# A change to a kernel

A Trainium2 kernel in raw Bass. Each change is traced through the code before it is run; then its result is given, and at the end why.

## The inputs

From the reference program:

~~~python
kernel_name = 'mk_conv_preact_d2_conv_nhwc768_r2_3e757d'
~~~

The reference program's inputs, by name, type and shape:

~~~text
x: float32 [4, 32, 32, 384]
L0_conv_in_proj_w: float32 [384, 384]
L0_conv_conv_w: float32 [192, 1, 3, 3]
L0_conv_conv_b: float32 [192]
L0_conv_x_proj_w: float32 [4, 56, 192]
L0_conv_dt_projs_w: float32 [4, 192, 24]
L0_conv_dt_projs_b: float32 [4, 192]
L0_conv_A_logs: float32 [768, 16]
L0_conv_Ds: float32 [768]
L0_conv_out_norm_g: float32 [192]
L0_conv_out_norm_b: float32 [192]
L0_conv_out_proj_w: float32 [384, 192]
L1_conv_router_w: float32 [4, 384]
L1_conv_router_b: float32 [4]
L1_conv_fc1_w: float32 [4, 96, 384]
L1_conv_fc1_b: float32 [4, 96]
L1_conv_fc2_w: float32 [4, 384, 96]
L1_conv_fc2_b: float32 [4, 384]
~~~

## The kernel

This version passes the check below. Parts that the changes do not touch are left out, as marked.

~~~python
from contextlib import ExitStack
import concourse.bass as bass
from concourse import mybir
F32 = mybir.dt.float32
BF16 = mybir.dt.bfloat16
ALU = mybir.AluOpType
ACT = mybir.ActivationFunctionType
AX_X = mybir.AxisListType.X
P = 128
BATCH = 4
HW = 32
L = HW * HW
C = 384
NC = C // P
DI = 192
HALF = DI - P
N = 16
R = 24
DIRS = 4
KIND = 3
PAIRS = BATCH // 2
TT = L // P
PAD = HW + 2
EXPERTS = 4
HID = 96
BANK = 512
PIECES = 3
PR = 32
UNIT = N
GROUP = 2 * UNIT
GROUPS = PAIRS * 2 * KIND
RING = 4
CROW_RING = 8
HC_RING = 8
LAG = 5
AHEAD = 2
C_AHEAD = 3
PREP = 3
LN2 = 0.693147
LOG_MAX = 80.0
def need(eng, semaphore, value):
    if isinstance(value, int) and value <= 0:
        return
    eng.wait_ge(semaphore, value)
def halves():
    return [slice(q * BANK, (q + 1) * BANK) for q in range(L // BANK)]
def head(nc, d, keep, keep_from):
    with ExitStack() as ctx:
        def sb(name, shape, dt=F32):
            return ctx.enter_context(nc.sbuf_tensor("h_" + name, shape, dt))
        def sem(name):
            return ctx.enter_context(nc.semaphore("h_" + name))
        eye, gavg = keep["eye"], keep["gavg"]
        win = sb("win", [P, NC, C])
        wx = sb("wx", [P, DIRS * KIND, P])
        conv_p = sb("conv_p", [P, KIND, 10])
        xin = sb("xin", [P, 2, TT, C])
        xt = sb("xt", [P, 2, NC, L])
        xn = sb("xn", [P, 2, NC, L])
        xpad = sb("xpad", [P, KIND, PAD, PAD])
        acc = sb("acc", [P, KIND, L])
        xc = sb("xc", [P, KIND, L])
        xct = sb("xct", [P, KIND, L])
        zt = sb("zt", [P, TT, 2 * DI])
        hi = sb("hi", [2 * PR, 2, L], BF16)
        mid = sb("mid", [2 * PR, 2, L], BF16)
        lo = sb("lo", [2 * PR, 2, L], BF16)
        rest = sb("rest", [2 * PR, L])
        dts = sb("dts", [P, 2, L])
        st = sb("st", [P, NC, 2, 6])
        mv = sb("mv", [P, BATCH, NC, 2])
        gmean = sb("gmean", [P, BATCH, NC])
        dev = sb("dev", [P, BATCH, NC])
        chan_var = sb("chan_var", [P, BATCH, NC])
        rstd = sb("rstd", [P, BATCH, NC])
        std = sb("std", [P, BATCH, NC])
        eps = sb("eps", [P, 1])
        big = [ctx.enter_context(nc.psum_tensor(f"h_big{i}", [P, L], F32)) for i in range(2)]
        pz = [ctx.enter_context(nc.psum_tensor(f"h_pz{i}", [P, BANK], F32)) for i in range(2)]
        pst = ctx.enter_context(nc.psum_tensor("h_pst", [P, BANK], F32))
        weights_in = sem("weights_in")
        kept_in = sem("kept_in")
        x_in = [sem(f"x_in{b}") for b in range(BATCH)]
        xt_out = [sem(f"xt_out{b}") for b in range(BATCH)]
# ... lines 85 to 92 stand in the diff
        xpad_ready = sem("xpad_ready")
# ... lines 94 to 100 stand in the diff
        xd_done = sem("xd_done")
        hi_ready = sem("hi_ready")
        rest_ready = sem("rest_ready")
        mid_ready = sem("mid_ready")
        lo_ready = sem("lo_ready")
        bc_out = [sem(f"bc_out{i}") for i in range(2)]
# ... lines 107 to 112 stand in the diff
                sp.dma_start(t[:], src).then_inc(weights_in, 16)
            for b in range(BATCH):
                if b >= 2:
                    sp.wait_ge(turned, NC * (b - 1))
                sp.dma_start(xin[:, b % 2], d["x"][b].rearrange("(t p) c -> p t c", p=P)).then_inc(x_in[b], 16)
            for pair in range(PAIRS):
                for b in (2 * pair, 2 * pair + 1):
                    sp.wait_ge(xt_ready, NC * (b + 1))
                    sp.dma_start(d["xt"][b].rearrange("c p l -> p c l"), xt[:, b % 2]).then_inc(xt_out[b], 16)
                sp.wait_ge(z_ready, TT * (pair + 1))
                sp.dma_start(d["sz"][pair], zt[:]).then_inc(z_out, 16)
                sp.wait_ge(xc_ready, KIND * (pair + 1))
                sp.dma_start(d["u"][pair, 0].rearrange("t p l -> p t l"), xc[:]).then_inc(u_out, 16)
                sp.wait_ge(xct_ready, KIND * (pair + 1))
                sp.dma_start(d["u"][pair, 1].rearrange("t p l -> p t l"), xct[:]).then_inc(u_out, 16)
                for k in range(DIRS):
                    i = xd(pair, k)
                    sp.wait_ge(lo_ready, i + 1)
                    for piece, t in enumerate((hi, mid, lo)):
                        for m in range(2):
                            sp.dma_start(d["bc"][pair, k, m, piece * PR:(piece + 1) * PR], t[m * PR:(m + 1) * PR, i % 2])\
                              .then_inc(bc_out[i % 2], 16)
                    sp.dma_start(d["dts"][pair, k], dts[2 * PR:P, i % 2]).then_inc(bc_out[i % 2], 16)
            for name, src in keep_from.items():
                sp.dma_start(keep[name][:], src).then_inc(kept_in, 16)
            sp.wait_ge(kept_in, 16 * len(keep_from))
            for b in range(BATCH):
                sp.wait_ge(xt_out[b], 16)
            sp.wait_ge(z_out, 16 * PAIRS)
            sp.wait_ge(u_out, 32 * PAIRS)
            for i in range(2):
                sp.wait_ge(bc_out[i], 16 * 7 * PAIRS * DIRS // 2)
# ... lines 145 to 184 stand in the diff
                                mm = pe.matmul(buf[:, q], win[:, c, 0:P], xn[:, kind, c, q], start=(c == 0), stop=(c == NC - 1))
                        else:
                            for b in range(2):
                                for c in range(NC):
# ... lines 189 to 195 stand in the diff
                        for c in range(NC):
                            mm = pe.matmul(pz[i % 2][:, b * DI:(b + 1) * DI], xn[:, b, c, t * P:(t + 1) * P], win[:, c, DI:C],
                                           start=(c == 0), stop=(c == NC - 1))
# ... lines 199 to 283 stand in the diff
            links = [0]
            def link(ins):
                links[0] += 1
# ... lines 287 to 347 stand in the diff
                    need(pool, xd_done, DIRS * pair)
                    nc.gpsimd.tensor_copy(xct[:, kind].rearrange("p (w h) -> p h w", w=HW),
                                          xc[:, kind].rearrange("p (h w) -> p h w", h=HW)).then_inc(xct_ready, 1)
def scan(nc, d, keep):
    with ExitStack() as ctx:
        def sb(name, shape, dt=F32):
            return ctx.enter_context(nc.sbuf_tensor("s_" + name, shape, dt))
        def sem(name):
            return ctx.enter_context(nc.semaphore("s_" + name))
        eye = keep["eye"]
        bc = sb("bc", [PIECES * PR, 2, 2, L], BF16)
        pick = sb("pick", [PIECES * PR, 2, N * P], BF16)
        dtr = sb("dtr", [2 * PR, 2, L])
        wdt = sb("wdt", [2 * PR, 2, P])
        par = sb("par", [P, 2, N + 3])
        u = sb("u", [P, 2, L])
        amin = sb("amin", [P, 2, N])
        aexp = sb("aexp", [P, 2, N])
        aneg = sb("aneg", [P, 2, N])
        dt_ = sb("dt", [P, 2, L])
        dtu = sb("dtu", [P, 2, L])
        ez = sb("ez", [P, L])
        rz = sb("rz", [P, L])
        lz = sb("lz", [P, L])
        qz = sb("qz", [P, L])
        a = sb("a", [P, RING, L])
        h = sb("h", [P, RING, L])
        hc = sb("hc", [P, HC_RING, L])
        du = sb("du", [P, L])
        crow = sb("crow", [P, CROW_RING, L])
        dsum = sb("dsum", [P, 1])
        yout = sb("yout", [P, L])
        pb = ctx.enter_context(nc.psum_tensor("s_pb", [P, 2, L], F32))
        pc = ctx.enter_context(nc.psum_tensor("s_pc", [P, L], F32))
        py = ctx.enter_context(nc.psum_tensor("s_py", [P, L], F32))
        dt_loads = [sem(f"dt_loads{i}") for i in range(2)]
        loads = [sem(f"loads{i}") for i in range(2)]
        b_row = sem("b_row")
        c_row = sem("c_row")
        crow_ready = sem("crow_ready")
        a_ready = sem("a_ready")
        b_ready = sem("b_ready")
        h_ready = sem("h_ready")
        hc_ready = sem("hc_ready")
        y_added = sem("y_added")
        y_taken = sem("y_taken")
        y_stored = sem("y_stored")
        z_done = sem("z_done")
        z_taken = sem("z_taken")
        e_ready = sem("e_ready")
        l_ready = sem("l_ready")
        q_ready = sem("q_ready")
        s_ready = sem("s_ready")
        s2_ready = sem("s2_ready")
        s3_ready = sem("s3_ready")
        dt_ready = sem("dt_ready")
        dtu_ready = sem("dtu_ready")
        amin_ready = sem("amin_ready")
        aexp_ready = sem("aexp_ready")
        a_neg_ready = sem("a_neg_ready")
        dsum_ready = sem("dsum_ready")
        skip_ready = sem("skip_ready")
        block = ctx.enter_context(nc.Block())
        def groups(eng, body):
            body(0, False)
            with eng.Fori(1, GROUPS - 1) as g:
                body(g, False)
            body(GROUPS - 1, True)
        def prepares(n, s, last):
            return n == PREP and not (last and s == 1)
        def c_steps(j, last):
            s, n = j // UNIT, j % UNIT
            steps = [j + C_AHEAD]
            if not (last and s == 1):
                if n == PREP:
                    steps = []
                elif n in (PREP + 1, PREP + 2):
# ... lines 425 to 427 left out
            return [i for i in steps if not (last and i >= GROUP)]
# ... lines 429 to 431 left out
        def _(sp):
            def load(s, rows):
                bc_row, kind, dts_row, par_row, u_row = rows
                for dst, src, arrived in (
# ... lines 436 to 442 left out
                ):
                    sp.dma_start(dst, src.rearrange("a p l -> p (a l)")).then_inc(arrived[s], 16)
            def rows_of(g, s):
                po, kind = g // KIND, g % KIND
                pair, k = po // 2, po % 2 + 2 * s
                return (pair * DIRS + k) * 2, kind, pair * DIRS + k, k * KIND + kind, g
# ... lines 449 to 467 left out
        def _(pe):
            def dt_product(g, s):
                pe.wait_ge(dt_loads[s], (g + 1) * DT_LOADED)
                for q in halves():
                    mm = pe.matmul(pc[:, q], wdt[:, s], dtr[:, s, q], start=True, stop=True)
                mm.then_inc(z_done, 1)
            def add_y(g, j):
# ... lines 475 to 477 left out
                if n == 0:
                    need(pe, y_taken, g)
                for q in halves():
                    mm = pe.matmul(py[:, q], eye[:], hc[:, n % HC_RING, q], start=(n == 0), stop=(n == GROUP - 1))
                mm.then_inc(y_added, 1)
            def spread_c(g, j, last=False):
# ... lines 484 to 487 left out
                need(pe, crow_ready, step)
                if n == PREP + C_AHEAD and not (last and s == 1):
                    pe.wait_ge(z_taken, g * 2 + j // UNIT + 2)
                for q in halves():
                    mm = pe.matmul(pc[:, q], pick[:, s, n * P:(n + 1) * P], bc[:, s, 1, q], start=True, stop=True)
                mm.then_inc(c_row, 1)
            def body(g, last):
                first = isinstance(g, int) and g == 0
                for j in range(GROUP):
                    s, n = j // UNIT, j % UNIT
                    step = g * GROUP + j
                    need(pe, h_ready, step - 1)
                    for q in halves():
                        mm = pe.matmul(pb[:, j % 2, q], pick[:, s, n * P:(n + 1) * P], bc[:, s, 0, q], start=True, stop=True)
                    mm.then_inc(b_row, 1)
                    rows = c_steps(j, last)
                    for c in rows[:-1]:
                        spread_c(g, c, last)
# ... lines 506 to 510 left out
                    if prepares(n, s, last):
# ... lines 512 to 515 left out
                    for c in rows[-1:]:
                        spread_c(g, c, last)
# ... lines 518 to 525 left out
        def _(act):
            def take_z(g, s, unit):
                act.wait_ge(z_done, unit + 1)
                act.wait_ge(dt_loads[s], (g + 1) * DT_LOADED)
                need(act, dt_ready, unit)
                nc.scalar.activation(rz[:], pc[:], ACT.Identity, bias=par[:, s, N:N + 1]).then_inc(z_taken, 1)
# ... lines 532 to 539 left out
            def ln_z(unit):
                act.wait_ge(e_ready, 2 * unit + 2)
                nc.scalar.activation(lz[:], ez[:], ACT.Ln, bias=1.0).then_inc(l_ready, 1)
            def decay(g, j):
# ... lines 544 to 548 left out
                need(act, h_ready, step - RING + 1)
                nc.scalar.activation(a[:, j % RING], dt_[:, s], ACT.Exp, scale=aneg[:, s, n:n + 1]).then_inc(a_ready, 1)
            def take_c(g, j):
                step = g * GROUP + j
                need(act, hc_ready, step - CROW_RING + 1)
                act.wait_ge(c_row, step + 1)
                nc.scalar.copy(crow[:, j % CROW_RING], pc[:]).then_inc(crow_ready, 1)
            def body(g, last):
                for j in range(GROUP):
                    s, n = j // UNIT, j % UNIT
                    rows = c_steps(j, last)
                    for c in rows[:-1]:
                        take_c(g, c)
                    if not (last and j + AHEAD >= GROUP):
# ... lines 563 to 565 left out
                    if last and s == 1:
# ... lines 567 to 586 left out
        def _(dve):
# ... lines 588 to 590 left out
            def softplus_1(unit):
                dve.wait_ge(e_ready, 2 * unit + 2)
                nc.vector.tensor_scalar(qz[:], ez[:], 1.0, -1.0, ALU.add, ALU.add).then_inc(q_ready, 1)
            def softplus_2(unit, s):
                dve.wait_ge(q_ready, unit + 1)
                dve.wait_ge(l_ready, unit + 1)
                nc.vector.tensor_tensor(qz[:], lz[:], qz[:], ALU.subtract).then_inc(s_ready, 1)
                dve.wait_ge(aexp_ready, unit + 1)
                nc.vector.tensor_scalar(aneg[:, s], aexp[:, s], -1.0, None, ALU.mult).then_inc(a_neg_ready, 1)
            def softplus_3(unit):
                dve.wait_ge(s2_ready, unit + 1)
                nc.vector.scalar_tensor_tensor(lz[:], ez[:], LN2, qz[:], ALU.mult, ALU.max).then_inc(s3_ready, 1)
            def softplus_4(unit, s):
                dve.wait_ge(s3_ready, unit + 1)
                nc.vector.scalar_tensor_tensor(dt_[:, s], rz[:], 0.0, lz[:], ALU.max, ALU.add).then_inc(dt_ready, 1)
            def take_y(g):
                dve.wait_ge(y_added, g * GROUP + GROUP)
                dve.wait_ge(skip_ready, g + 1)
                need(dve, y_stored, g * 16)
                nc.vector.tensor_tensor(yout[:], du[:], py[:], ALU.add).then_inc(y_taken, 1)
            def skip_part(g):
                dve.wait_ge(loads[1], (g + 1) * LOADED)
                nc.vector.tensor_tensor(dsum[:], par[:, 1, N + 1:N + 2], par[:, 1, N + 2:N + 3], ALU.add).then_inc(dsum_ready, 1)
                dve.wait_ge(dsum_ready, g + 1)
                need(dve, y_taken, g)
                nc.vector.tensor_scalar(du[:], u[:, 1], dsum[:], None, ALU.mult).then_inc(skip_ready, 1)
            def body(g, last):
                for j in range(GROUP):
# ... lines 619 to 627 left out
                    nc.vector.tensor_tensor(pb[:, j % 2], dtu[:, s], pb[:, j % 2], ALU.mult).then_inc(b_ready, 1)
                    dve.wait_ge(b_ready, step + 1)
                    dve.wait_ge(a_ready, step + 1)
                    need(dve, hc_ready, step - RING + 1)
                    f = flow(s)
                    nc.vector.tensor_tensor_scan(h[:, j % RING, f], a[:, j % RING, f], pb[:, j % 2, f], 0.0, ALU.mult, ALU.add)\
                      .then_inc(h_ready, 1)
                    if last and s == 1:
# ... lines 636 to 655 left out
        def _(pool):
            def add_e(unit):
                pool.wait_ge(s_ready, unit + 1)
                nc.gpsimd.tensor_tensor(qz[:], qz[:], ez[:], ALU.add).then_inc(s2_ready, 1)
            def times_u(g, unit, s):
                pool.wait_ge(loads[s], (g + 1) * LOADED)
                pool.wait_ge(dt_ready, unit + 1)
                nc.gpsimd.tensor_tensor(dtu[:, s], dt_[:, s], u[:, s], ALU.mult).then_inc(dtu_ready, 1)
            def body(g, last):
                for j in range(GROUP):
# ... lines 666 to 669 left out
                    need(pool, y_added, step - HC_RING + 1)
                    nc.gpsimd.tensor_tensor(hc[:, j % HC_RING], h[:, j % RING], crow[:, j % CROW_RING], ALU.mult).then_inc(hc_ready, 1)
                    if last and s == 1:
# ... lines 673 to 680 left out
def tail(nc, d, keep):
    with ExitStack() as ctx:
        def sb(name, shape, dt=F32):
            return ctx.enter_context(nc.sbuf_tensor("t_" + name, shape, dt))
        def sem(name):
            return ctx.enter_context(nc.semaphore("t_" + name))
        eye, gavg, wout, gam, bet, wr, rb, w1, b1, w2, b2, spread, eyeb = (
            keep[k] for k in ("eye", "gavg", "wout", "gam", "bet", "wr", "rb", "w1", "b1", "w2", "b2", "spread", "eyeb"))
# ... lines 689 to 691 left out
        sz = sb("sz", [P, TT, 2, DI])
        gated = sb("gated", [P, TT, KIND, P])
        yg = sb("yg", [P, KIND, L])
        st = sb("st", [P, NC, 2, 6])
# ... lines 696 to 698 left out
        mv = sb("mv", [P, NC, 2])
        gmean = sb("gmean", [P, NC])
        dev = sb("dev", [P, NC])
        chan_var = sb("chan_var", [P, NC])
        std = sb("std", [P, NC])
        rstd = sb("rstd", [P, NC])
        eps = sb("eps", [P, 1])
        xt = sb("xt", [P, NC, L])
        x1 = sb("x1", [P, 2, NC, L])
        xn = sb("xn", [P, 2, NC, L])
# ... lines 709 to 715 left out
        parts = sb("parts", [P, TT, PIECES, PR], BF16)
        combt = sb("combt", [PIECES * PR, L], BF16)
        b2_hi = sb("b2_hi", [PIECES * PR, C], BF16)
        b2_mid = sb("b2_mid", [PIECES * PR, C], BF16)
        b2_rest = sb("b2_rest", [PIECES * PR, C])
        b2_parts = sb("b2_parts", [PIECES * PR, C], BF16)
        hid = sb("hid", [P, NC, L])
        out = sb("out", [P, 4, C])
        big = [ctx.enter_context(nc.psum_tensor(f"t_big{i}", [P, L], F32)) for i in range(2)]
        small = [ctx.enter_context(nc.psum_tensor(f"t_small{i}", [P, BANK], F32)) for i in range(3)]
        stat = ctx.enter_context(nc.psum_tensor("t_stat", [P, BANK], F32))
# ... lines 727 to 741 left out
        stats = sem("stats")
        sums = sem("sums")
        std_ready = sem("std_ready")
        xn_ready = sem("xn_ready")
# ... lines 746 to 758 left out
        def stage(b):
            nxt = b + 1 < BATCH
# ... lines 761 to 767 left out
            steps += [("OP", b + 2, c) for c in range(NC)] if b + 2 < BATCH else []
# ... lines 769 to 773 left out
        for b in range(BATCH):
# ... lines 775 to 777 left out
        def big_of(*step):
            return big[large.index(step) % 2]
        def small_of(*step):
            return small[little.index(step) % 3]
        def emptied(step):
# ... lines 783 to 786 left out
        def _(sp):
            for pair in range(PAIRS):
                at = pair * 2 * KIND
                need(sp, yt_done, TT * pair)
                sp.dma_start(y0[:], d["y_flat"][at:at + KIND].rearrange("t p l -> p t l")).then_inc(y0_in, 16)
                need(sp, sum_ready, KIND * pair)
                sp.dma_start(y1[:], d["y_flat"][at + KIND:at + 2 * KIND].rearrange("t p l -> p t l")).then_inc(y1_in, 16)
                need(sp, gate_ready, pair)
                sp.dma_start(sz[:].rearrange("p t b c -> p t (b c)"), d["sz"][pair]).then_inc(sz_in, 16)
                if pair == 0:
                    for b in range(2):
                        need(sp, x1_ready, NC * b)
                        sp.dma_start(xt[:], d["xt"][b].rearrange("c p l -> p c l")).then_inc(xt_in, 16)
            for b in range(BATCH):
                for t in range(TT):
# ... lines 802 to 804 left out
                    if t == 0 and b + 2 < BATCH:
                        sp.wait_ge(x1_ready, NC * (b + 2))
                        sp.dma_start(xt[:], d["xt"][b + 2].rearrange("c p l -> p c l")).then_inc(xt_in, 16)
            for i in range(4):
                sp.wait_ge(out_stored[i], 16 * BATCH * TT // 4)
        @block.tensor
        def _(pe):
            def y_to_tokens(pair, t):
                if t == 0:
                    pe.wait_ge(sum_ready, KIND * (pair + 1))
                for kind in range(KIND):
                    mm = pe.transpose(small_of("YT", pair, t)[:, kind * P:(kind + 1) * P], y0[:, kind, t * P:(t + 1) * P], eye[:])
                mm.then_inc(yt_done, 1)
            def gated_back(pair, kind):
                pe.wait_ge(gate_ready, pair + 1)
                for t in range(TT):
                    mm = pe.transpose(big_of("BK", pair, kind)[:, t * P:(t + 1) * P], gated[:, t, kind], eye[:])
                mm.then_inc(back_done, 1)
            def out_proj(b, c):
# ... lines 824 to 826 left out
                for q in halves():
                    buf = big_of("OP", b, c)[:, q]
                    pe.matmul(buf, wout[:, 0, c * P:(c + 1) * P], yg[:, o, q], start=True, stop=False)
                    mm = pe.matmul(buf, wout[r, 1, c * P:(c + 1) * P], yg[r, 2, q], start=False, stop=True)
                mm.then_inc(op_done, 1)
            def average(b, step):
                pe.wait_ge(stats, 2 * b + step + 1)
                need(pe, lg_ready, b)
                for co in range(NC):
                    for ci in range(NC):
                        rhs = mv[:, ci, 0:1] if step == 0 else chan_var[:, ci:ci + 1]
                        col = step * NC + co
                        mm = pe.matmul(stat[:, col:col + 1], gavg[:, ci * NC + co], rhs, start=(ci == 0), stop=(ci == NC - 1))
                mm.then_inc(sums, 1)
            def logits(b):
                pe.wait_ge(xn_ready, b + 1)
                for t in range(TT):
                    for c in range(NC):
                        mm = pe.matmul(stat[:, 64 + t * EXPERTS:64 + (t + 1) * EXPERTS], xn[:, b % 2, c, t * P:(t + 1) * P], wr[:, c],
                                       start=(c == 0), stop=(c == NC - 1))
                mm.then_inc(lg_done, 1)
            def first_layer(b, j):
                for q in halves():
                    for c in range(NC):
                        mm = pe.matmul(big_of("F1", b, j)[:, q], w1[:, c, j * P:(j + 1) * P], xn[:, b % 2, c, q],
                                       start=(c == 0), stop=(c == NC - 1))
                mm.then_inc(f1_done, 1)
            def turn_weights(b):
                pe.wait_ge(comb_ready, b + 1)
                buf = small_of("CT", b)[:].bitcast(BF16)
                for t in range(TT):
                    mm = pe.transpose(buf[0:PIECES * PR, t * P:(t + 1) * P], parts[:, t].rearrange("p a r -> p (a r)"), eyeb[:])
                mm.then_inc(ct_done, 1)
            def spread_weights(b, j):
                pe.wait_ge(small_taken, little.index(("CT", b)) + 1)
                for q in halves():
                    mm = pe.matmul(big_of("SP", b, j)[:, q], spread[:, j * P:(j + 1) * P], combt[0:PR, q], start=True, stop=True)
                mm.then_inc(sp_done, 1)
            def second_layer(b, t):
# ... lines 866 to 873 left out
                for c in range(NC):
                    mm = pe.matmul(ps[:, c * P:(c + 1) * P], x1[:, b % 2, c, tok], eye[:], start=False, stop=(c == NC - 1),
                                   skip_group_check=True)
                mm.then_inc(f2_done, 1)
# ... lines 878 to 880 left out
            for step in order:
                if step in large and large.index(step) >= 2:
                    pe.wait_ge(*emptied(large[large.index(step) - 2]))
# ... lines 884 to 887 left out
        def _(act):
            def take_yt(pair):
                for t in range(TT):
                    act.wait_ge(yt_done, pair * TT + t + 1)
                    need(act, gate_ready, pair)
                    src = small_of("YT", pair, t)
                    nc.scalar.copy(yt[:, t, :, 0:P], src[:, 0:2 * P].rearrange("p (b c) -> p b c", b=2))
                    nc.scalar.copy(yt[:, t, :, P:DI], src[:, 2 * P:3 * P].rearrange("p (b c) -> p b c", b=2)).then_inc(small_taken, 1)
            def root_ln(pair):
                act.wait_ge(ln_stat, pair + 1)
                nc.scalar.activation(ln_r[:], ln_mv[:, :, :, 1], ACT.Sqrt, bias=eps[:]).then_inc(ln_std, 1)
            def take_back(pair):
                need(act, op_done, 2 * NC * pair)
                for kind in range(KIND):
                    act.wait_ge(back_done, pair * KIND + kind + 1)
                    nc.scalar.copy(yg[:, kind], big_of("BK", pair, kind)[:]).then_inc(yg_ready, 1)
            def root(b):
                act.wait_ge(sums, 2 * b + 2)
                nc.scalar.activation(std[:], stat[:, NC:2 * NC], ACT.Sqrt, bias=eps[:]).then_inc(std_ready, 1)
# ... lines 907 to 909 left out
            def gelu(b, j):
                act.wait_ge(f1_done, NC * b + j + 1)
                if j == 0:
                    need(act, f2_done, TT * b)
                nc.scalar.activation(hid[:, j], big_of("F1", b, j)[:], ACT.Gelu, bias=b1[:, j:j + 1]).then_inc(gelu_ready, 1)
            def take_weights(b):
                act.wait_ge(ct_done, b + 1)
                nc.scalar.copy(combt[:], small_of("CT", b)[0:PIECES * PR].bitcast(BF16)).then_inc(small_taken, 1)
            def take_out(b):
                for t in range(TT):
                    i = b * TT + t
                    act.wait_ge(f2_done, i + 1)
                    need(act, out_stored[i % 4], 16 * (i // 4))
                    nc.scalar.copy(out[:, i % 4], small_of("F2", b, t)[:, 0:C]).then_inc(small_taken, 1)
# ... lines 924 to 926 left out
            root(0)
            take_yt(1)
            for b in range(BATCH):
# ... lines 930 to 932 left out
                if b + 1 < BATCH:
                    root(b + 1)
# ... lines 935 to 941 left out
        def add_orientations(eng, tt, pair):
# ... lines 943 to 964 left out
        def _(dve):
            chain = ctx.enter_context(nc.semaphore("t_chain"))
            links = [0]
            def link(ins):
                links[0] += 1
                ins.then_inc(chain, 1)
                dve.wait_ge(chain, links[0])
            V = nc.vector
            def ln_stats(pair):
                for t in range(TT):
                    dve.wait_ge(small_taken, little.index(("YT", pair, t)) + 1)
                    for b in range(2):
                        last = V.bn_stats(ln_st[:, t, b], yt[:, t, b])
                link(last)
                for t in range(TT):
                    for b in range(2):
                        last = V.bn_aggr(ln_mv[:, t, b], ln_st[:, t, b])
                last.then_inc(ln_stat, 1)
            def ln_apply(pair):
# ... lines 984 to 986 left out
                for t in range(TT):
                    for b in range(2):
                        last = V.tensor_scalar(yt[:, t, b], yt[:, t, b], ln_mv[:, t, b, 0:1], ln_r[:, t, b:b + 1], ALU.subtract, ALU.mult)
                last.then_inc(yln, 1)
            def residual(b, c):
# ... lines 992 to 996 left out
                for h, q in enumerate(halves()):
                    last = V.bn_stats(st[:, c, h], x1[:, b % 2, c, q])
                link(last)
                last = V.bn_aggr(mv[:, c], st[:, c].rearrange("p a s -> p (a s)"))
# ... lines 1001 to 1009 left out
            def normalise(b):
                dve.wait_ge(std_ready, b + 1)
                link(V.reciprocal(rstd[:], std[:]))
                need(dve, f1_done, NC * (b - 1))
                for c in range(NC):
                    last = V.tensor_scalar(xn[:, b % 2, c], x1[:, b % 2, c], gmean[:, c:c + 1], rstd[:, c:c + 1], ALU.subtract, ALU.mult)
                last.then_inc(xn_ready, 1)
# ... lines 1017 to 1092 left out
def kept(nc, ctx, d):
    def sb(name, shape, dt=F32):
        return ctx.enter_context(nc.sbuf_tensor("k_" + name, shape, dt))
    keep = dict(
        eye=sb("eye", [P, P]), eyeb=sb("eyeb", [P, P], BF16), gavg=sb("gavg", [P, NC * NC, P]),
# ... lines 1098 to 1110 left out
    dts = scratch("dts", (PAIRS, DIRS, 2 * PR, L))
# ... lines 1112 to 1116 left out
        xt=scratch("xt", (BATCH, NC, P, L)), sz=scratch("sz", (PAIRS, P, TT, 2 * DI)),
# ... lines 1118 to 1136 left out
    wx = np.zeros((DIRS, KIND, P, P), f)
    xw = a["L0_conv_x_proj_w"]
    for kind in range(KIND):
# ... lines 1140 to 1155 left out
    for kind in range(KIND):
# ... lines 1157 to 1214 left out
~~~

## The check

Each version is built for the chip and then run in the instruction-level simulator with its race detector on. The run must end, and the outputs must be finite and agree with the reference within bounds. A version can fail by a data race, a semaphore race, a deadlock, NaN or inf, wrong values, a read of memory that it has not written, or a refusal by the build. The simulator fills memory that was never written with NaN and refuses most reads of bytes that still belong to an earlier tile. The race detector takes semaphore waits and drains, with what follows from them, as order. Queue order serves between TensorE's matmuls and transposes, except in the row-tile case below; on another engine it does not order a compute instruction's write after an earlier compute instruction's read, whatever the distance. It also counts as data races, when nothing orders them, two engines on one PSUM bank and 32-partition quadrant, reads included; two matmuls from different row tiles of one tiling mode into one bank and quadrant; and two Pool instructions in which different Q7 cores both read or both write the same 16 partitions, the cores being counted from each operand's start partition. A wait on an engine's compute instruction covers its earlier compute instructions. Most reads of SBUF or PSUM bytes last written under another tensor's name are refused, padding included.

## Change 1, to the kernel above

~~~diff
--- before.py
+++ after.py
@@ -85,8 +85,10 @@
         borders = sem("borders")
         turned = sem("turned")
         xt_ready = sem("xt_ready")
-        stats = sem("stats")
-        sums = sem("sums")
+        chan_stats = sem("chan_stats")
+        mean_sums = sem("mean_sums")
+        var_stats = sem("var_stats")
+        var_sums = sem("var_sums")
         std_ready = sem("std_ready")
         xn_ready = sem("xn_ready")
         xh_done = sem("xh_done")
@@ -94,7 +96,7 @@
         z_done = sem("z_done")
         z_ready = sem("z_ready")
         z_out = sem("z_out")
-        conv_step = sem("conv_step")
+        convolved = [sem(f"convolved{kind}") for kind in range(KIND)]
         xc_ready = sem("xc_ready")
         xct_ready = sem("xct_ready")
         u_out = sem("u_out")
@@ -107,6 +109,21 @@
         block = ctx.enter_context(nc.Block())
         def xd(pair, k):
             return pair * DIRS + k
+        def use_t(b, c):
+            return b * NC + c if b < 3 else b * NC + c + KIND
+        def use_x(pair, kind):
+            return 3 * NC + kind if pair == 0 else BATCH * NC + KIND + kind
+        def use_p(pair, k):
+            return BATCH * NC + PAIRS * KIND + xd(pair, k)
+        emptied = {}
+        for b in range(BATCH):
+            for c in range(NC):
+                emptied[use_t(b, c)] = (xt_ready, b * NC + c + 1)
+        for pair in range(PAIRS):
+            for kind in range(KIND):
+                emptied[use_x(pair, kind)] = (xpad_ready, pair * KIND + kind + 1)
+            for k in range(DIRS):
+                emptied[use_p(pair, k)] = (rest_ready, xd(pair, k) + 1)
         @block.sync
         def _(sp):
             for t, src in ((eye, d["eye"]), (win, d["win"]), (gavg, d["gavg"]), (wx, d["wx"]), (conv_p, d["conv_p"])):
@@ -145,40 +162,30 @@
         @block.tensor
         def _(pe):
             pe.wait_ge(weights_in, 16 * 5)
-            def transposes(pair):
-                for b in (2 * pair, 2 * pair + 1):
-                    pe.wait_ge(x_in[b], 16)
-                    for c in range(NC):
-                        i = b * NC + c
-                        if b % 2 == 0 and c < 2:
-                            if pair:
-                                pe.wait_ge(xpad_ready, KIND * pair)
-                        else:
-                            pe.wait_ge(xt_ready, i - 1)
-                        for t in range(TT):
-                            mm = pe.transpose(big[i % 2][:, t * P:(t + 1) * P], xin[:, b % 2, t, c * P:(c + 1) * P], eye[:])
-                        mm.then_inc(turned, 1)
-            def group_stats(pair):
-                for b in (2 * pair, 2 * pair + 1):
-                    for step, src in ((0, mv), (1, chan_var)):
-                        pe.wait_ge(stats, 2 * b + step + 1)
-                        for co in range(NC):
-                            for ci in range(NC):
-                                rhs = mv[:, b, ci, 0:1] if step == 0 else chan_var[:, b, ci:ci + 1]
-                                col = (b * 2 + step) * NC + co
-                                mm = pe.matmul(pst[:, col:col + 1], gavg[:, ci * NC + co], rhs,
-                                               start=(ci == 0), stop=(ci == NC - 1))
-                        mm.then_inc(sums, 1)
-            def in_proj(pair):
+            def big_for(use):
+                if use >= 2:
+                    pe.wait_ge(*emptied[use - 2])
+                return big[use % 2]
+            def transposes(b):
+                pe.wait_ge(x_in[b], 16)
+                for c in range(NC):
+                    buf = big_for(use_t(b, c))
+                    for t in range(TT):
+                        mm = pe.transpose(buf[:, t * P:(t + 1) * P], xin[:, b % 2, t, c * P:(c + 1) * P], eye[:])
+                    mm.then_inc(turned, 1)
+            def averages(b, step):
+                pe.wait_ge((chan_stats, var_stats)[step], b + 1)
+                for co in range(NC):
+                    for ci in range(NC):
+                        rhs = mv[:, b, ci, 0:1] if step == 0 else chan_var[:, b, ci:ci + 1]
+                        col = (b * 2 + step) * NC + co
+                        mm = pe.matmul(pst[:, col:col + 1], gavg[:, ci * NC + co], rhs,
+                                       start=(ci == 0), stop=(ci == NC - 1))
+                mm.then_inc((mean_sums, var_sums)[step], 1)
+            def in_proj_x(pair):
                 pe.wait_ge(xn_ready, 2 * (pair + 1))
-                pe.wait_ge(xt_ready, NC * 2 * (pair + 1))
-                if pair:
-                    pe.wait_ge(rest_ready, DIRS * pair)
                 for kind in range(KIND):
-                    i = pair * KIND + kind
-                    buf = big[kind % 2]
-                    if kind == 2:
-                        pe.wait_ge(xpad_ready, i - 1)
+                    buf = big_for(use_x(pair, kind))
                     for q in halves():
                         if kind < 2:
                             for c in range(NC):
@@ -189,7 +196,8 @@
                                     mm = pe.matmul(buf[b * HALF:(b + 1) * HALF, q], win[:, c, P:DI], xn[:, b, c, q],
                                                    start=(c == 0), stop=(c == NC - 1))
                     mm.then_inc(xh_done, 1)
-                for t in range(TT):
+            def in_proj_z(pair, tiles):
+                for t in tiles:
                     i = pair * TT + t
                     need(pe, z_ready, i - 1)
                     for b in range(2):
@@ -199,85 +207,115 @@
                     mm.then_inc(z_done, 1)
             def x_proj(pair):
                 for k in range(DIRS):
-                    i = xd(pair, k)
                     src = xct if k % 2 else xc
-                    need(pe, xct_ready if k % 2 else xc_ready, KIND * (pair + 1))
-                    if k < 2:
-                        pe.wait_ge(xt_ready, NC * 2 * min(pair + 2, PAIRS))
-                        pe.wait_ge(xpad_ready, KIND * (pair + 1))
-                    else:
-                        pe.wait_ge(rest_ready, i - 1)
+                    pe.wait_ge(xct_ready if k % 2 else xc_ready, KIND * (pair + 1))
+                    buf = big_for(use_p(pair, k))
                     for q in halves():
                         for t in range(KIND):
-                            mm = pe.matmul(big[k % 2][:, q], wx[:, k * KIND + t], src[:, t, q], start=(t == 0), stop=(t == KIND - 1))
+                            mm = pe.matmul(buf[:, q], wx[:, k * KIND + t], src[:, t, q], start=(t == 0), stop=(t == KIND - 1))
                     mm.then_inc(xd_done, 1)
             transposes(0)
-            group_stats(0)
-            in_proj(0)
             transposes(1)
-            group_stats(1)
+            for b in range(2):
+                averages(b, 0)
+                averages(b, 1)
+            transposes(2)
+            in_proj_x(0)
+            transposes(3)
+            in_proj_z(0, range(0, 4))
+            averages(2, 0)
+            in_proj_z(0, range(4, 6))
+            averages(2, 1)
+            averages(3, 0)
+            in_proj_z(0, range(6, TT))
+            averages(3, 1)
+            in_proj_x(1)
             x_proj(0)
-            in_proj(1)
+            in_proj_z(1, range(0, 4))
             x_proj(1)
+            in_proj_z(1, range(4, TT))
         @block.scalar
         def _(act):
-            def copy_xt(pair):
-                for b in (2 * pair, 2 * pair + 1):
-                    for c in range(NC):
-                        i = b * NC + c
-                        act.wait_ge(turned, i + 1)
-                        if b >= 2:
-                            act.wait_ge(xt_out[b - 2], 16)
-                            act.wait_ge(xn_ready, b - 1)
-                        nc.scalar.copy(xt[:, b % 2, c], big[i % 2][:]).then_inc(xt_ready, 1)
-            def root(pair):
-                for b in (2 * pair, 2 * pair + 1):
-                    act.wait_ge(sums, 2 * b + 2)
-                    nc.scalar.activation(std[:, b], pst[:, (b * 2 + 1) * NC:(b * 2 + 2) * NC], ACT.Sqrt,
-                                         bias=eps[:]).then_inc(std_ready, 1)
+            def copy_xt(b):
+                for c in range(NC):
+                    act.wait_ge(turned, b * NC + c + 1)
+                    if b >= 2:
+                        act.wait_ge(xt_out[b - 2], 16)
+                        act.wait_ge(xn_ready, b - 1)
+                    nc.scalar.copy(xt[:, b % 2, c], big[use_t(b, c) % 2][:]).then_inc(xt_ready, 1)
+            def root(b):
+                act.wait_ge(var_sums, b + 1)
+                nc.scalar.activation(std[:, b], pst[:, (b * 2 + 1) * NC:(b * 2 + 2) * NC], ACT.Sqrt,
+                                     bias=eps[:]).then_inc(std_ready, 1)
             def fill_xpad(pair):
                 act.wait_ge(borders, 1)
                 for kind in range(KIND):
                     act.wait_ge(xh_done, pair * KIND + kind + 1)
-                    need(act, conv_step, pair * KIND * 9)
-                    nc.scalar.copy(xpad[:, kind, 1:HW + 1, 1:HW + 1], big[kind % 2][:].rearrange("p (h w) -> p h w", h=HW))\
-                      .then_inc(xpad_ready, 1)
-            def silu_z(pair):
-                for t in range(TT):
+                    need(act, convolved[kind], pair * 9)
+                    nc.scalar.copy(xpad[:, kind, 1:HW + 1, 1:HW + 1],
+                                   big[use_x(pair, kind) % 2][:].rearrange("p (h w) -> p h w", h=HW)).then_inc(xpad_ready, 1)
+            def silu_z(pair, tiles):
+                for t in tiles:
                     i = pair * TT + t
                     act.wait_ge(z_done, i + 1)
                     need(act, z_out, 16 * pair)
                     nc.scalar.activation(zt[:, t], pz[i % 2][:, 0:2 * DI], ACT.Silu).then_inc(z_ready, 1)
-            def silu_conv(pair):
-                for kind in range(KIND):
-                    act.wait_ge(conv_step, (pair * KIND + kind + 1) * 9)
-                    need(act, u_out, 32 * pair)
-                    need(act, xct_ready, KIND * pair)
-                    need(act, xd_done, DIRS * pair)
-                    nc.scalar.activation(xc[:, kind], acc[:, kind], ACT.Silu, bias=conv_p[:, kind, 9:10]).then_inc(xc_ready, 1)
-            def split(pair):
-                for k in range(DIRS):
-                    i = xd(pair, k)
-                    src = big[k % 2]
-                    act.wait_ge(xd_done, i + 1)
-                    need(act, bc_out[i % 2], 16 * 7 * (i // 2))
-                    nc.scalar.copy(dts[2 * PR:P, i % 2], src[2 * PR:P, :])
-                    nc.scalar.copy(hi[:, i % 2], src[0:2 * PR, :]).then_inc(hi_ready, 1)
-                    act.wait_ge(rest_ready, i + 1)
-                    nc.scalar.copy(mid[:, i % 2], rest[:]).then_inc(mid_ready, 1)
+            def silu_conv(pair, kind):
+                act.wait_ge(convolved[kind], (pair + 1) * 9)
+                need(act, u_out, 32 * pair)
+                need(act, xct_ready, KIND * pair)
+                need(act, xd_done, DIRS * pair)
+                nc.scalar.activation(xc[:, kind], acc[:, kind], ACT.Silu, bias=conv_p[:, kind, 9:10]).then_inc(xc_ready, 1)
+            def split(pair, k):
+                i = xd(pair, k)
+                src = big[use_p(pair, k) % 2]
+                act.wait_ge(xd_done, i + 1)
+                need(act, bc_out[i % 2], 16 * 7 * (i // 2))
+                nc.scalar.copy(dts[2 * PR:P, i % 2], src[2 * PR:P, :])
+                nc.scalar.copy(hi[:, i % 2], src[0:2 * PR, :]).then_inc(hi_ready, 1)
+                act.wait_ge(rest_ready, i + 1)
+                nc.scalar.copy(mid[:, i % 2], rest[:]).then_inc(mid_ready, 1)
             act.wait_ge(weights_in, 16 * 5)
             copy_xt(0)
+            copy_xt(1)
             root(0)
+            root(1)
+            copy_xt(2)
             fill_xpad(0)
-            silu_z(0)
-            copy_xt(1)
-            silu_conv(0)
-            root(1)
-            split(0)
+            copy_xt(3)
+            silu_z(0, range(0, 4))
+            silu_conv(0, 0)
+            silu_z(0, range(4, 6))
+            silu_conv(0, 1)
+            silu_z(0, range(6, TT))
+            root(2)
+            root(3)
+            silu_conv(0, 2)
             fill_xpad(1)
-            silu_z(1)
-            silu_conv(1)
-            split(1)
+            for k in range(DIRS):
+                split(0, k)
+            silu_z(1, range(0, 2))
+            silu_conv(1, 0)
+            silu_z(1, range(2, 4))
+            silu_conv(1, 1)
+            silu_conv(1, 2)
+            for k in range(3):
+                split(1, k)
+            silu_z(1, range(4, 5))
+            split(1, 3)
+            silu_z(1, range(5, TT))
+        def convolve(eng, pair, kind):
+            eng.wait_ge(xpad_ready, pair * KIND + kind + 1)
+            need(eng, xc_ready, KIND * pair)
+            out = acc[:, kind].rearrange("p (h w) -> p h w", h=HW)
+            for tap in range(9):
+                view = xpad[:, kind, tap // 3:tap // 3 + HW, tap % 3:tap % 3 + HW]
+                w = conv_p[:, kind, tap:tap + 1]
+                if tap == 0:
+                    eng.tensor_scalar(out, view, w, None, ALU.mult).then_inc(convolved[kind], 1)
+                else:
+                    eng.wait_ge(convolved[kind], pair * 9 + tap)
+                    eng.scalar_tensor_tensor(out, view, w, out, ALU.mult, ALU.add).then_inc(convolved[kind], 1)
         @block.vector
         def _(dve):
             chain = ctx.enter_context(nc.semaphore("h_chain"))
@@ -287,61 +325,66 @@
                 ins.then_inc(chain, 1)
                 dve.wait_ge(chain, links[0])
             link(nc.vector.memset(eps[:], 1e-5))
-            def normalise(pair):
-                for b in (2 * pair, 2 * pair + 1):
-                    for c in range(NC):
-                        dve.wait_ge(xt_ready, b * NC + c + 1)
-                        for h, q in enumerate(halves()):
-                            last = nc.vector.bn_stats(st[:, c, h], xt[:, b % 2, c, q])
-                        link(last)
-                        last = nc.vector.bn_aggr(mv[:, b, c], st[:, c].rearrange("p a s -> p (a s)"))
-                    last.then_inc(stats, 1)
-                    dve.wait_ge(stats, 2 * b + 1)
-                    dve.wait_ge(sums, 2 * b + 1)
-                    link(nc.vector.tensor_copy(gmean[:, b], pst[:, b * 2 * NC:(b * 2 + 1) * NC]))
-                    link(nc.vector.tensor_tensor(dev[:, b], mv[:, b, :, 0], gmean[:, b], ALU.subtract))
-                    link(nc.vector.tensor_tensor(dev[:, b], dev[:, b], dev[:, b], ALU.mult))
-                    nc.vector.tensor_tensor(chan_var[:, b], mv[:, b, :, 1], dev[:, b], ALU.add).then_inc(stats, 1)
-                    dve.wait_ge(std_ready, b + 1)
-                    link(nc.vector.reciprocal(rstd[:, b], std[:, b]))
-                    need(dve, z_done, TT * pair)
-                    for c in range(NC):
-                        last = nc.vector.tensor_scalar(xn[:, b % 2, c], xt[:, b % 2, c], gmean[:, b, c:c + 1],
-                                                       rstd[:, b, c:c + 1], ALU.subtract, ALU.mult)
-                    last.then_inc(xn_ready, 1)
-            def convolve(pair):
-                for kind in range(KIND):
-                    dve.wait_ge(xpad_ready, pair * KIND + kind + 1)
-                    need(dve, xc_ready, KIND * pair)
-                    out = acc[:, kind].rearrange("p (h w) -> p h w", h=HW)
-                    for tap in range(9):
-                        view = xpad[:, kind, tap // 3:tap // 3 + HW, tap % 3:tap % 3 + HW]
-                        w = conv_p[:, kind, tap:tap + 1]
-                        at = (pair * KIND + kind) * 9 + tap
-                        if tap == 0:
-                            nc.vector.tensor_scalar(out, view, w, None, ALU.mult).then_inc(conv_step, 1)
-                        else:
-                            dve.wait_ge(conv_step, at)
-                            nc.vector.scalar_tensor_tensor(out, view, w, out, ALU.mult, ALU.add).then_inc(conv_step, 1)
-            def split(pair):
-                for k in range(DIRS):
-                    i = xd(pair, k)
-                    dve.wait_ge(hi_ready, i + 1)
-                    need(dve, lo_ready, i)
-                    nc.vector.tensor_tensor(rest[:], big[k % 2][0:2 * PR, :], hi[:, i % 2], ALU.subtract).then_inc(rest_ready, 1)
-                    dve.wait_ge(mid_ready, i + 1)
-                    nc.vector.tensor_tensor(lo[:, i % 2], rest[:], mid[:, i % 2], ALU.subtract).then_inc(lo_ready, 1)
+            def channel_stats(b):
+                for c in range(NC):
+                    dve.wait_ge(xt_ready, b * NC + c + 1)
+                    for h, q in enumerate(halves()):
+                        last = nc.vector.bn_stats(st[:, c, h], xt[:, b % 2, c, q])
+                    link(last)
+                    last = nc.vector.bn_aggr(mv[:, b, c], st[:, c].rearrange("p a s -> p (a s)"))
+                last.then_inc(chan_stats, 1)
+            def about_group(b):
+                dve.wait_ge(chan_stats, b + 1)
+                dve.wait_ge(mean_sums, b + 1)
+                link(nc.vector.tensor_copy(gmean[:, b], pst[:, b * 2 * NC:(b * 2 + 1) * NC]))
+                link(nc.vector.tensor_tensor(dev[:, b], mv[:, b, :, 0], gmean[:, b], ALU.subtract))
+                link(nc.vector.tensor_tensor(dev[:, b], dev[:, b], dev[:, b], ALU.mult))
+                nc.vector.tensor_tensor(chan_var[:, b], mv[:, b, :, 1], dev[:, b], ALU.add).then_inc(var_stats, 1)
+            def normalise(b):
+                dve.wait_ge(std_ready, b + 1)
+                link(nc.vector.reciprocal(rstd[:, b], std[:, b]))
+                need(dve, z_done, TT * (b // 2))
+                for c in range(NC):
+                    last = nc.vector.tensor_scalar(xn[:, b % 2, c], xt[:, b % 2, c], gmean[:, b, c:c + 1],
+                                                   rstd[:, b, c:c + 1], ALU.subtract, ALU.mult)
+                last.then_inc(xn_ready, 1)
+            def split(pair, k):
+                i = xd(pair, k)
+                dve.wait_ge(hi_ready, i + 1)
+                need(dve, lo_ready, i)
+                nc.vector.tensor_tensor(rest[:], big[use_p(pair, k) % 2][0:2 * PR, :], hi[:, i % 2], ALU.subtract)\
+                  .then_inc(rest_ready, 1)
+                dve.wait_ge(mid_ready, i + 1)
+                nc.vector.tensor_tensor(lo[:, i % 2], rest[:], mid[:, i % 2], ALU.subtract).then_inc(lo_ready, 1)
             dve.wait_ge(weights_in, 16 * 5)
+            channel_stats(0)
+            about_group(0)
+            channel_stats(1)
+            about_group(1)
             normalise(0)
-            convolve(0)
             normalise(1)
-            split(0)
-            convolve(1)
-            split(1)
+            channel_stats(2)
+            convolve(dve, 0, 0)
+            channel_stats(3)
+            about_group(2)
+            convolve(dve, 0, 1)
+            about_group(3)
+            normalise(2)
+            normalise(3)
+            convolve(dve, 1, 0)
+            split(0, 0)
+            split(0, 1)
+            convolve(dve, 1, 1)
+            split(0, 2)
+            split(0, 3)
+            for k in range(DIRS):
+                split(1, k)
         @block.gpsimd
         def _(pool):
             nc.gpsimd.memset(xpad[:], 0.0).then_inc(borders, 1)
+            pool.wait_ge(weights_in, 16 * 5)
             for pair in range(PAIRS):
+                convolve(pool, pair, 2)
                 for kind in range(KIND):
                     pool.wait_ge(xc_ready, pair * KIND + kind + 1)
                     need(pool, u_out, 32 * pair)
~~~

### Trace

1. Hunks in order.
- Hunk 1: `stats`/`sums` become `chan_stats`, `mean_sums`, `var_stats`, `var_sums`.
- Hunk 2: `conv_step` becomes one `convolved[kind]` each.
- Hunk 3: adds `use_t`, `use_x`, `use_p` and a table `emptied` over the two `big` PSUM tensors.
- Hunk 4: PE split into per-batch `transposes` and `averages` (on `pst`), `in_proj_x`, and `in_proj_z` by tiles (on `pz`).
- Hunk 5: `x_proj` uses `big_for`; PE, ACT and the shared `convolve` are reordered.
- Hunk 6: DVE split into `channel_stats`, `about_group`, `normalise`, `split`, reordered; Pool runs `convolve(pool, pair, 2)`.

2. Do the `big` numbers follow PE order? `use_t` gives 0..2, 3..5, 6..8 for b = 0, 1, 2. `use_x(0)` is 9..11, `use_t(3)` is 12..14, `use_x(1)` is 15..17, and `use_p` is 18..25. PE issues transposes 0, 1, 2, `in_proj_x(0)`, transposes 3, `in_proj_x(1)`, `x_proj(0)`, `x_proj(1)`: the same order. Use 9 waits on `emptied[7]` = xt_ready 8, use 12 on xpad_ready 2, use 18 on xpad_ready 5, use 25 on rest_ready 6 (use 23, `split(1,1)`). For a `use_p` buffer, ACT's reads precede `hi_ready`, on which DVE's `rest` waits, so `rest_ready` covers both readers. The rotation holds.

3. `st` is rewritten by `channel_stats(1)` after `bn_aggr` read it. `about_group(0)` has `dve.wait_ge(chan_stats, b + 1)`, which covers those aggregations. Between batches 2 and 3, `convolve(dve, 0, 0)` waits on its own taps, and those later instructions cover the earlier reads. No race on `st`.

4. Pool's convolution: `memset(xpad)` precedes it, and `xpad_ready` comes from ACT after `borders`, so it is ordered. Each tap after the first waits for `pair * 9 + tap`. The operands lie in SBUF: `acc`, `xpad`, `conv_p`, the last loaded under `weights_in`, on which Pool now waits. `xpad` and `conv_p` are fp32 on the same 128 partitions, so each Q7 core keeps its own 16. The Trainium skill does not list `scalar_tensor_tensor` among Pool's common operations, nor does it forbid it; a refusal remains a small open risk.

5. `pst` is one [P, 512] fp32 tensor, 2 KiB per partition, hence one bank. Its users are PE `averages` (writes), DVE `tensor_copy(gmean...)` (reads) and ACT `root` (reads). The PSUM page of the Trainium skill says two engines on the same bank and quadrant collide even at disjoint columns. Does each new order keep them apart?
- `averages(0,0)` writes columns 0..2, mean_sums = 1.
- DVE reads columns 0..2, then var_stats = 1.
- `averages(0,1)` waits var_stats 1, writes columns 3..5, var_sums = 1. DVE's read is ordered before this.
- ACT `root(0)` waits var_sums 1 and reads columns 3..5, std_ready = 1.
- `averages(1,0)` waits only `chan_stats` 2 and writes columns 6..8.

6. What could put `root(0)` before `averages(1,0)`? `chan_stats` 2 is raised by DVE's `channel_stats(1)`. Its waits are xt_ready 4, 5, 6 and its own links. ACT raises those counts in `copy_xt(1)`, which ACT issues before `root(0)`, so they carry nothing about `root(0)`. The std_ready wait sits in `normalise(0)`, which DVE now runs only after `about_group(1)`. PE itself never waits on std_ready. In the old code, `normalise` waited std_ready for batch b before batch b+1's statistics, and that chain is gone.

So ACT's read of `pst` and PE's write of `pst` have no order in either direction: all 128 partitions, one bank. `about_group(1)` on DVE also reads `pst`, after mean_sums 2, again unordered with `root(0)`. The same holds at `averages(3,0)` (chan_stats 4) against `root(2)` (var_sums 3). This is a data race by bank, whatever the timing.

7. The remaining queues: can everything finish? SP for pair 1 has `sp.wait_ge(z_ready, TT * (pair + 1))` = 16 before its `k` loop stores `bc` and `dts`. ACT's tail runs `silu_z(1, range(0, 2))`, `silu_conv(1, 0)`, `silu_z(1, range(2, 4))`, both remaining `silu_conv`s, then `split(1, 0..2)`, with z_ready at 8 + 4 = 12.
- `split(1,0)`: i = 4, bc_out[0] >= 224. Pair 0's i = 0 and 2 give 2 * 7 * 16 = 224. It proceeds.
- `split(1,1)`: i = 5, bc_out[1] >= 224, proceeds.
- `split(1,2)`: i = 6, bc_out[0] >= 16 * 7 * 3 = 336. The third 112 comes from i = 4, which SP stores only after z_ready 16.

z_ready 13 to 16 come from `silu_z(1, range(4, 5))` and `silu_z(1, range(5, TT))`, both after `split(1,2)` in ACT's queue. ACT waits for SP and SP waits for ACT: a hang, on every schedule.

8. Earlier cycles, checked briefly. `copy_xt(2)` needs xt_out[0] and xn_ready 1, both reachable after `root(0)`. Z tiles 6 and 7 need z_ready 5 and 6, supplied by `silu_z(0, range(4, 6))`, which stands behind `silu_conv(0, 0)`; DVE convolves that before `channel_stats(3)`. `about_group(2)` needs mean_sums 3, which PE gives after z tiles 0..3. `root(2)` follows `silu_z(0, range(6, TT))`. Nothing stalls before `split(1,2)`.

9. Weighing. Two faults are certain: the unordered accesses to the `pst` bank, met with batches 0 and 1 at the start of the head, and the hang at `split(1,2)`, near its end. A detector that judges accesses as they execute meets the bank race first; one that reported only after a finished run would leave the hang. The Pool operand rule is a lesser risk. The forecast is a data race on `pst` between ACT's `root(0)` and PE's `averages(1, 0)`, with deadlock as second choice.

Verdict before the run: it fails with a data race (chance of passing: 2 in 100).

### Result

The version was refused by the build.

~~~text
ValueError: I-1008: Engine Pool is invalid for TensorScalarPtr instruction. Must be DVE. A scalar_tensor_tensor runs only on the Vector engine (DVE), and the compiler refuses the program. Use nc.vector.scalar_tensor_tensor
  line 1167, in bass_vision_mamba_moe: head(nc, d, keep, keep_from)
  line 382, in head: @block.gpsimd
  line 387, in _: convolve(pool, pair, 2)
  line 318, in convolve: eng.scalar_tensor_tensor(out, view, w, out, ALU.mult, ALU.add).then_inc(convolved[kind], 1)
~~~

## Trying a fix

Step 4 left open whether Pool takes `scalar_tensor_tensor`. It does not: `convolve(pool, pair, 2)`, added by hunk 6 (line 387), reaches line 318 at tap 1, where the build stops with I-1008. Tap 0's `tensor_scalar` got past that check. Pool must form each later tap without the fused form: a product into a buffer of its own, then a `tensor_tensor` add, with waits both ways and still nine `convolved[2]` increments per pair. Moving kind 2 to DVE would undo the offload. The refusal also hid the faults of steps 6 and 7. `averages(b, 0)` needs `std_ready` b, so `root(2)` must precede `silu_z(0, range(6, TT))`, whose tiles PE issues after `averages(3, 0)`. Z tiles 4 to 7 must precede `split(1, 2)`, which awaits 336 on `bc_out[0]`.

~~~diff
--- before.py
+++ after.py
@@ -67,4 +67,5 @@
         lo = sb("lo", [2 * PR, 2, L], BF16)
         rest = sb("rest", [2 * PR, L])
+        prod = sb("prod", [P, HW, HW])
         dts = sb("dts", [P, 2, L])
         st = sb("st", [P, NC, 2, 6])
@@ -102,4 +103,5 @@
         u_out = sem("u_out")
         xd_done = sem("xd_done")
+        scaled = sem("scaled")
         hi_ready = sem("hi_ready")
         rest_ready = sem("rest_ready")
@@ -176,4 +178,5 @@
             def averages(b, step):
                 pe.wait_ge((chan_stats, var_stats)[step], b + 1)
+                need(pe, std_ready, b)
                 for co in range(NC):
                     for ci in range(NC):
@@ -288,6 +291,6 @@
             silu_z(0, range(4, 6))
             silu_conv(0, 1)
+            root(2)
             silu_z(0, range(6, TT))
-            root(2)
             root(3)
             silu_conv(0, 2)
@@ -300,9 +303,9 @@
             silu_conv(1, 1)
             silu_conv(1, 2)
-            for k in range(3):
+            for k in range(2):
                 split(1, k)
-            silu_z(1, range(4, 5))
+            silu_z(1, range(4, TT))
+            split(1, 2)
             split(1, 3)
-            silu_z(1, range(5, TT))
         def convolve(eng, pair, kind):
             eng.wait_ge(xpad_ready, pair * KIND + kind + 1)
@@ -316,5 +319,10 @@
                 else:
                     eng.wait_ge(convolved[kind], pair * 9 + tap)
-                    eng.scalar_tensor_tensor(out, view, w, out, ALU.mult, ALU.add).then_inc(convolved[kind], 1)
+                    if kind == 2:
+                        eng.tensor_scalar(prod[:], view, w, None, ALU.mult).then_inc(scaled, 1)
+                        eng.wait_ge(scaled, pair * 8 + tap)
+                        eng.tensor_tensor(out, prod[:], out, ALU.add).then_inc(convolved[kind], 1)
+                    else:
+                        eng.scalar_tensor_tensor(out, view, w, out, ALU.mult, ALU.add).then_inc(convolved[kind], 1)
         @block.vector
         def _(dve):
~~~

Pool now uses `tensor_scalar`, which the build passed at tap 0, and `tensor_tensor`, which `scan` already runs there. `scaled` orders product before add, and `convolved[2]` orders add before the next product. `std_ready` orders every `root` read before PE's next write to `pst`, and the moved calls leave no cycle in the queues as recounted. The new buffer takes 4 KiB per partition; the printed head tensors total about 172,000 bytes besides the kept ones, so it likely fits. A later refusal of Pool's pointer scalar is the main risk. Chance of passing: 82 in 100.

The patched version passed the check.

The patched version passed, but was not run on a chip. Pool keeps kind 2, for one more buffer, semaphore and instruction per tap. "`averages(b, 0)` needs `std_ready` b" is too wide: xn_ready 2 already covered b = 2, and z_done 7 ordered the write of `averages(3, 0)` before `root(2)`. Step 6's race needed the wait at b = 1. At b = 3 two other accesses needed order against `root(2)`: DVE's read in `about_group(3)` and PE's write in `averages(3, 1)`. The wait in `averages(3, 0)` gives both, and it forced the `root(2)` move. The Pool call is in the seventh hunk of change 1, not in hunk 6. No hunk was tested alone.

## Why change 1 failed

The rule that decides the case is one of instruction and engine: `scalar_tensor_tensor` belongs to the Vector engine, whatever its operands and waits are. The refusal comes during the build, before any semaphore or PSUM bank can matter. In the kernel before the change the instruction was written `nc.vector.scalar_tensor_tensor`, inside the DVE block, and the same line reached through `convolve(dve, 0, 0)` remains legal.

The trace in hindsight. Step 4 reached the place and left it: "a refusal remains a small open risk." It checked memory, partitions and semaphores, but left open whether Pool has the instruction. The printed code held a hint, though no proof: each earlier `scalar_tensor_tensor` is on `nc.vector`, while Pool is given `memset`, `tensor_copy` and `tensor_tensor`. The Trainium skill's VectorE page names this instruction among those whose SBUF start partitions the compiler back end compares.

Step 9 then ranked two simulator faults above the refusal. A refusal, if it comes, is met before either of them.

The `pst` race of step 6 between `root(0)` and `averages(1, 0)`, and the hang of step 7, follow from the printed waits. Step 6 is wrong that the same holds for `averages(3, 0)` against `root(2)`: ACT runs `silu_z(0, range(6, TT))` before `root(2)`, and its wait for z_done 7 covers `averages(3, 0)`, which PE issues before that tile. The unordered PE write there is `averages(3, 1)`, which waits only for var_stats 4. DVE's read in `about_group(3)`, after mean_sums 4, is unordered with `root(2)` too. Step 1 also miscounts the hunks: there are seven. The one that starts at old line 189 holds the head of `in_proj_z`, so `x_proj` and the ACT code are in the sixth, and the DVE and Pool code is in the seventh. For the hang, recounting 224, 336 and z_ready 12 gives the same numbers. No run showed either fault, since the failing version was never built. The patched version closes both by waits and queue order, and it passed.

To carry over. When a change moves work to another engine through an engine argument, check each instruction in the helper against what that engine can run, before its semaphores. Here one tap opcode was accepted on Pool and the next refused.
